# Rescheduling the last expert-weight split and the second-layer FFN weight split around the dispatch scatter and the first expert tile

A Trainium2 kernel in raw Bass, reviewed for correctness before it was run.

## The reference

~~~python
import numpy as np
import jax
import jax.numpy as jnp
def _softmax(x, axis=-1):
    return jax.nn.softmax(x, axis=axis)
def _gelu(x):
    return jax.nn.gelu(x, approximate=True)
def _silu(x):
    return jax.nn.silu(x)
def _sigmoid(x):
    return jax.nn.sigmoid(x)
def _layernorm(x, axis=-1, eps=1e-05):
    m = jnp.mean(x, axis=axis, keepdims=True)
    v = jnp.var(x, axis=axis, keepdims=True)
    return (x - m) / jnp.sqrt(v + eps)
def _scatter_add(tgt, idx, src, axis=0):
    return tgt.at[idx].add(src)
def _segment_sum(src, seg, n):
    return jax.ops.segment_sum(src, seg, n)
kernel_name = 'mk_adaln_d2_jaxref_r8_f9ac0c'
def setup_inputs(seed: int=0):
    np.random.seed(seed)
    _w = jnp.asarray
    def _L0_attn_setup():
        import jax, jax.numpy as jnp
        import numpy as np
        D_MODEL = 128
        D_K = 128
        LN_EPS = 1e-05
        key = jax.random.key(seed)
        k1, k2, k3 = jax.random.split(key, 3)
        B, N = (4, 1024)
        J = jax.random.normal(k1, (B, N, D_MODEL), dtype=jnp.float32)
        s = 1.0 / np.sqrt(D_MODEL)
        W_Q = jax.random.uniform(k2, (D_K, D_MODEL), jnp.float32, -s, s)
        W_K = jax.random.uniform(k3, (D_K, D_MODEL), jnp.float32, -s, s)
        gamma = jnp.ones((D_MODEL,), jnp.float32)
        beta = jnp.zeros((D_MODEL,), jnp.float32)
        return {'J': J, 'W_Q': W_Q, 'W_K': W_K, 'gamma': gamma, 'beta': beta}
    _L0_attn_in = _L0_attn_setup()
    def _L0_ffn_setup():
        import jax, jax.numpy as jnp
        import numpy as np
        NUM_EXPERTS = 8
        TOP_K = 2
        D = 128
        H = 4 * D
        B, S = (4, 256)
        key = jax.random.key(seed)
        ks = jax.random.split(key, 8)
        s = 0.02
        return {'x': jax.random.normal(ks[0], (B, S, D), dtype=jnp.float32), 'gate_w': jax.random.normal(ks[1], (NUM_EXPERTS, D), dtype=jnp.float32) * s, 'gate_b': jnp.zeros((NUM_EXPERTS,), dtype=jnp.float32), 'w1': jax.random.normal(ks[2], (NUM_EXPERTS, D, H), dtype=jnp.float32) * s, 'b1': jnp.zeros((NUM_EXPERTS, H), dtype=jnp.float32), 'w2': jax.random.normal(ks[3], (NUM_EXPERTS, H, D), dtype=jnp.float32) * s, 'b2': jnp.zeros((NUM_EXPERTS, D), dtype=jnp.float32)}
    _L0_ffn_in = _L0_ffn_setup()
    _L0_c = _w((lambda *s: np.random.randn(*s).astype(np.float32) * 0.05)(4, 128))
    _L0_wmod = _w((lambda *s: np.random.randn(*s).astype(np.float32) * 0.05)(128, 6 * 128) * 128 ** (-0.5))
    def _L1_attn_setup():
        import jax, jax.numpy as jnp
        import numpy as np
        HEADS = 16
        DIM_HEAD = 64
        ANCHORS = 64
        DIM = 128
        INNER = HEADS * DIM_HEAD
        SCALE = DIM_HEAD ** (-0.5)
        key = jax.random.key(seed)
        ks = jax.random.split(key, 5)
        b, n = (8, 512)
        x = jax.random.normal(ks[0], (b, n, DIM), dtype=jnp.float32)
        W_emb = jax.random.normal(ks[1], (2 * INNER, DIM), dtype=jnp.float32) * DIM ** (-0.5)
        W_anchor = jax.random.normal(ks[2], (ANCHORS, DIM_HEAD), dtype=jnp.float32) * DIM_HEAD ** (-0.5)
        W_out = jax.random.normal(ks[3], (DIM, INNER), dtype=jnp.float32) * INNER ** (-0.5)
        b_out = jnp.zeros((DIM,), dtype=jnp.float32)
        return {'x': x, 'W_emb': W_emb, 'W_anchor': W_anchor, 'W_out': W_out, 'b_out': b_out}
    _L1_attn_in = _L1_attn_setup()
    def _L1_ffn_setup():
        import jax, jax.numpy as jnp
        import numpy as np
        D_IN, D_HID = (128, 512)
        def _ternary(key, shape):
            return jax.random.randint(key, shape, -1, 2).astype(jnp.float32)
        def _tlin(x, w, s):
            return jnp.einsum('bsi,oi->bso', x, w) * s
        key = jax.random.key(seed)
        ks = jax.random.split(key, 12)
        inv = lambda fan: 1.0 / np.sqrt(fan).astype(np.float32)
        return {'x': jax.random.normal(ks[0], (4, 256, D_IN), dtype=jnp.float32), 'w1_w': _ternary(ks[1], (D_HID, D_IN)), 'w1_s': jax.random.uniform(ks[2], (D_HID,), dtype=jnp.float32) * inv(D_IN), 'w2_w': _ternary(ks[3], (D_HID, D_IN)), 'w2_s': jax.random.uniform(ks[4], (D_HID,), dtype=jnp.float32) * inv(D_IN), 'h1_w': _ternary(ks[5], (D_HID, D_HID)), 'h1_s': jax.random.uniform(ks[6], (D_HID,), dtype=jnp.float32) * inv(D_HID), 'h2_w': _ternary(ks[7], (D_HID, D_HID)), 'h2_s': jax.random.uniform(ks[8], (D_HID,), dtype=jnp.float32) * inv(D_HID), 'w3_w': _ternary(ks[9], (D_IN, D_HID)), 'w3_s': jax.random.uniform(ks[10], (D_IN,), dtype=jnp.float32) * inv(D_HID)}
    _L1_ffn_in = _L1_ffn_setup()
    _L1_c = _w((lambda *s: np.random.randn(*s).astype(np.float32) * 0.05)(4, 128))
    _L1_wmod = _w((lambda *s: np.random.randn(*s).astype(np.float32) * 0.05)(128, 6 * 128) * 128 ** (-0.5))
    _d = {'L0_attn_J': _L0_attn_in['J'], 'L0_attn_W_Q': _L0_attn_in['W_Q'], 'L0_attn_W_K': _L0_attn_in['W_K'], 'L0_attn_gamma': _L0_attn_in['gamma'], 'L0_attn_beta': _L0_attn_in['beta'], 'L0_ffn_gate_w': _L0_ffn_in['gate_w'], 'L0_ffn_gate_b': _L0_ffn_in['gate_b'], 'L0_ffn_w1': _L0_ffn_in['w1'], 'L0_ffn_b1': _L0_ffn_in['b1'], 'L0_ffn_w2': _L0_ffn_in['w2'], 'L0_ffn_b2': _L0_ffn_in['b2'], 'L0_c': _L0_c, 'L0_wmod': _L0_wmod, 'L1_attn_W_emb': _L1_attn_in['W_emb'], 'L1_attn_W_anchor': _L1_attn_in['W_anchor'], 'L1_attn_W_out': _L1_attn_in['W_out'], 'L1_attn_b_out': _L1_attn_in['b_out'], 'L1_ffn_w1_w': _L1_ffn_in['w1_w'], 'L1_ffn_w1_s': _L1_ffn_in['w1_s'], 'L1_ffn_w2_w': _L1_ffn_in['w2_w'], 'L1_ffn_w2_s': _L1_ffn_in['w2_s'], 'L1_ffn_h1_w': _L1_ffn_in['h1_w'], 'L1_ffn_h1_s': _L1_ffn_in['h1_s'], 'L1_ffn_h2_w': _L1_ffn_in['h2_w'], 'L1_ffn_h2_s': _L1_ffn_in['h2_s'], 'L1_ffn_w3_w': _L1_ffn_in['w3_w'], 'L1_ffn_w3_s': _L1_ffn_in['w3_s'], 'L1_c': _L1_c, 'L1_wmod': _L1_wmod}
    _x0 = _d['L0_attn_J']
    _d['L0_attn_J'] = jax.random.normal(jax.random.fold_in(jax.random.key(seed), 1), (4, 1024, 128), dtype=_x0.dtype)
    del _x0
    return _d
def reference(L0_attn_J, L0_attn_W_Q, L0_attn_W_K, L0_attn_gamma, L0_attn_beta, L0_ffn_gate_w, L0_ffn_gate_b, L0_ffn_w1, L0_ffn_b1, L0_ffn_w2, L0_ffn_b2, L0_c, L0_wmod, L1_attn_W_emb, L1_attn_W_anchor, L1_attn_W_out, L1_attn_b_out, L1_ffn_w1_w, L1_ffn_w1_s, L1_ffn_w2_w, L1_ffn_w2_s, L1_ffn_h1_w, L1_ffn_h1_s, L1_ffn_h2_w, L1_ffn_h2_s, L1_ffn_w3_w, L1_ffn_w3_s, L1_c, L1_wmod):
    def _L0_attn_ref(J, W_Q, W_K, gamma, beta):
        import jax, jax.numpy as jnp
        import numpy as np
        D_MODEL = 128
        D_K = 128
        LN_EPS = 1e-05
        Q = jnp.einsum('bnd,kd->bnk', J, W_Q)
        K = jnp.einsum('bnd,kd->bnk', J, W_K)
        M = jnp.einsum('bnk,bnd->bkd', K, J)
        J_new = jnp.einsum('bnk,bkd->bnd', Q, M) / jnp.sqrt(jnp.float32(D_K)) + J
        mu = jnp.mean(J_new, axis=-1, keepdims=True)
        var = jnp.mean(jnp.square(J_new - mu), axis=-1, keepdims=True)
        return (J_new - mu) * jax.lax.rsqrt(var + LN_EPS) * gamma + beta
    def _L0_ffn_ref(x, gate_w, gate_b, w1, b1, w2, b2):
        import jax, jax.numpy as jnp
        import numpy as np
        NUM_EXPERTS = 8
        TOP_K = 2
        D = 128
        H = 4 * D
        B, S = (4, 256)
        orig_shape = x.shape
        xf = x.reshape(-1, orig_shape[-1])
        gates = xf @ gate_w.T + gate_b
        weights, indices = jax.lax.top_k(gates, TOP_K)
        weights = jax.nn.softmax(weights, axis=-1)
        out = jnp.zeros_like(xf)
        for e in range(NUM_EXPERTS):
            w_e = jnp.sum(weights * (indices == e), axis=-1, keepdims=True)
            h = jax.nn.gelu(xf @ w1[e] + b1[e], approximate=False)
            out = out + w_e * (h @ w2[e] + b2[e])
        return out.reshape(orig_shape)
    def _L1_attn_ref(x, W_emb, W_anchor, W_out, b_out):
        import jax, jax.numpy as jnp
        import numpy as np
        HEADS = 16
        DIM_HEAD = 64
        ANCHORS = 64
        DIM = 128
        INNER = HEADS * DIM_HEAD
        SCALE = DIM_HEAD ** (-0.5)
        b, n, _ = x.shape
        emb = x @ W_emb.T
        qk, v = jnp.split(emb, 2, axis=-1)
        qk = qk.reshape(b, n, HEADS, DIM_HEAD).transpose(0, 2, 1, 3)
        v = v.reshape(b, n, HEADS, DIM_HEAD).transpose(0, 2, 1, 3)
        anchor_B = qk @ W_anchor.T * SCALE
        attn = jax.nn.softmax(anchor_B, axis=-1)
        s = jnp.sum(attn, axis=-2)
        recip = s ** (-1.0)
        recip = jnp.where(jnp.isinf(recip), 0.0, recip)
        out = jnp.einsum('bhna,bhnd->bhad', attn, v)
        out = recip[..., None] * out
        out = jnp.einsum('bhna,bhad->bhnd', attn, out)
        out = out.transpose(0, 2, 1, 3).reshape(b, n, INNER)
        return out @ W_out.T + b_out
    def _L1_ffn_ref(x, w1_w, w1_s, w2_w, w2_s, h1_w, h1_s, h2_w, h2_s, w3_w, w3_s):
        import jax, jax.numpy as jnp
        import numpy as np
        D_IN, D_HID = (128, 512)
        def _ternary(key, shape):
            return jax.random.randint(key, shape, -1, 2).astype(jnp.float32)
        def _tlin(x, w, s):
            return jnp.einsum('bsi,oi->bso', x, w) * s
        h = jax.nn.silu(_tlin(x, w1_w, w1_s)) * _tlin(x, w2_w, w2_s)
        h = jax.nn.gelu(_tlin(h, h1_w, h1_s), approximate=False)
        h = jax.nn.gelu(_tlin(h, h2_w, h2_s), approximate=False)
        return _tlin(h, w3_w, w3_s)
    x = L0_attn_J
    mod = (_silu(L0_c) @ L0_wmod).reshape(L0_c.shape[0], 6, 1, -1)
    sa, ca, ga, sb, cb, gb = (mod[:, 0], mod[:, 1], mod[:, 2], mod[:, 3], mod[:, 4], mod[:, 5])
    ga = (2 * (ga >= 0) - 1) * jnp.maximum(jnp.abs(ga), 0.25)
    gb = (2 * (gb >= 0) - 1) * jnp.maximum(jnp.abs(gb), 0.25)
    h = _layernorm(x, axis=-1) * (1 + ca) + sa
    x = x + ga * _L0_attn_ref(h, L0_attn_W_Q, L0_attn_W_K, L0_attn_gamma, L0_attn_beta)
    h = _layernorm(x, axis=-1) * (1 + cb) + sb
    x = x + gb * _L0_ffn_ref(h, L0_ffn_gate_w, L0_ffn_gate_b, L0_ffn_w1, L0_ffn_b1, L0_ffn_w2, L0_ffn_b2)
    mod = (_silu(L1_c) @ L1_wmod).reshape(L1_c.shape[0], 6, 1, -1)
    sa, ca, ga, sb, cb, gb = (mod[:, 0], mod[:, 1], mod[:, 2], mod[:, 3], mod[:, 4], mod[:, 5])
    ga = (2 * (ga >= 0) - 1) * jnp.maximum(jnp.abs(ga), 0.25)
    gb = (2 * (gb >= 0) - 1) * jnp.maximum(jnp.abs(gb), 0.25)
    h = _layernorm(x, axis=-1) * (1 + ca) + sa
    x = x + ga * _L1_attn_ref(h, L1_attn_W_emb, L1_attn_W_anchor, L1_attn_W_out, L1_attn_b_out)
    h = _layernorm(x, axis=-1) * (1 + cb) + sb
    x = x + gb * _L1_ffn_ref(h, L1_ffn_w1_w, L1_ffn_w1_s, L1_ffn_w2_w, L1_ffn_w2_s, L1_ffn_h1_w, L1_ffn_h1_s, L1_ffn_h2_w, L1_ffn_h2_s, L1_ffn_w3_w, L1_ffn_w3_s)
    return x
_drawn_inputs = setup_inputs
def setup_inputs(seed=0):
    import zlib
    import numpy as np
    out = dict(_drawn_inputs(seed))
    spreads = {'L0_attn_gamma': (1.0, 0.2),
     'L0_attn_beta': (0.0, 0.1),
     'L0_ffn_gate_b': (0.0, 0.1),
     'L0_ffn_b1': (0.0, 0.1),
     'L0_ffn_b2': (0.0, 0.1),
     'L1_attn_b_out': (0.0, 0.1)}
    factors = {}
    for name, (base, spread) in spreads.items():
        noise = np.random.default_rng([zlib.crc32(name.encode()), seed]).standard_normal(out[name].shape)
        drawn = base * np.exp(spread * noise) if base else spread * noise
        out[name] = jnp.asarray(drawn.astype(out[name].dtype))
    for name, factor in factors.items():
        out[name] = (out[name] * factor).astype(out[name].dtype)
    return out
~~~

## The kernel before

This version passed the check below.

Parts that the change does not touch are left out, as marked.

~~~python
import itertools
from contextlib import ExitStack
import concourse.bass as bass
from concourse import mybir
ALU = mybir.AluOpType
ACT = mybir.ActivationFunctionType
F32 = mybir.dt.float32
F32R = mybir.dt.float32r
I32 = mybir.dt.int32
U32 = mybir.dt.uint32
X = mybir.AxisListType.X
B, N, D = 4, 1024, 128
T = N // 128
G, GT = 2, 4
GW = GT * 128
E, HC = 8, 4
H, DH, A = 16, 64, 64
AC = H * A // 128
EPS = 1e-5
ACT_HI = (0, 2)
TOP_K = 2
REGION = B * N + GW
HW = GW // 2
WIDE, HALVES = B * N * TOP_K // GW, E - 1
NT = WIDE + HALVES
TILE_ORDER = [16, 0, 1, 17, 2, 3, 4, 18, 5, 6, 7, 19, 8, 9, 10, 20, 11, 12, 13, 21, 14, 15, 22]
DUMMY = E * REGION
LATE_LOADS = 10
REST_FROM = 4
NCOL = 9
C1A0, SA0, C1B0, SB0, GA1, GABO, C1B1, SB1, GBS3 = range(NCOL)
NROW = 5
R_GG, R_GBETA, R_GB0, R_C1A1, R_SA1 = range(NROW)
TINY = 2.938737e-39
TAKEN = -3.0e38
ROOT_BITS = 1597463007.0
PREP_STEPS, MAIN_STEPS = 12, 84
# ... lines 38 to 82 left out
def build(nc, ins, out):
    ctx = ExitStack()
    with ctx:
        def sb(name, shape, dt=F32):
            return ctx.enter_context(nc.sbuf_tensor(name, shape, dt))
        def sem(name):
            return ctx.enter_context(nc.semaphore(name))
# ... lines 90 to 116 left out
        unit = sb("unit", [128, NT])
        wgt = sb("wgt", [128, B, TOP_K, T])
        pos = sb("pos", [128, B, TOP_K, T], I32)
        xbase = sb("xbase", [128, NT], I32)
        ypos = sb("ypos", [128, B, TOP_K, T], I32)
        expert = sb("expert", [128, NT], I32)
        padrow = sb("padrow", [128, E], I32)
# ... lines 124 to 134 left out
        LNS = ("L0a", "L0i", "L0b", "L1a", "L1b")
# ... lines 136 to 145 left out
        best = sb("best", [128, 4, T])
        chosen = sb("chosen", [128, B, TOP_K, T, E])
        place = sb("place", [128, TOP_K, T, E])
        rank = sb("rank", [128, T, E])
        posf = sb("posf", [128, B, TOP_K, T])
        sel = sb("sel", [128, T, E], F32R)
        tot = sb("tot", [128, E], F32R)
# ... lines 153 to 171 left out
        parts = [at(f"parts{i}", 24 * i + 8, [128, 2, 2, 2, 512], F32R) for i in range(2)]
        ffn_raw = at("ffn_raw", 0, [128, 5632])
        w_emb = at("w_emb", 48, [128, H * 128])
        w_oa = at("w_oa", 94, [128, H, 128])
# ... lines 176 to 200 left out
        yT = at("yT", 90, [128, 2, GW])
        moved = at("moved", 64, [128, B * TOP_K * T, E])
        movedf = at("movedf", 66, [128, B * TOP_K * T])
        mseg = at("mseg", 67, [128, 8, 2 * E])
        mten = at("mten", 68, [128, 8, NT])
# ... lines 206 to 213 left out
        xb = at("xb", 72, [128, 2, T, 128])
        yb = at("yb", 80, [128, TOP_K, T, 128])
        ps = ctx.enter_context(nc.psum_tensor("ps", [128, 8, 512], F32))
        scratch = nc.dram_tensor("rows_by_batch", (B, NROW * 128), F32, kind="Internal").ap()
        wsplit = nc.dram_tensor("w_split", (E, 128, 2048), F32, kind="Internal").ap()
        disp = nc.dram_tensor("rows_by_expert", (DUMMY + GW, 128), F32, kind="Internal").ap()
        ydisp = nc.dram_tensor("y_by_expert", ((2 * WIDE + HALVES) * HW, 128), F32, kind="Internal").ap()
# ... lines 221 to 227 left out
        w_stored = [sem(f"w_stored{q}") for q in range(2)]
        scattered = [sem(f"scattered{b}") for b in range(2)]
        u_pool, u_silu = sem("consts_made"), sem("silu_made")
        pe_setup = Once(sem("pe_setup"), ["cols0", "raw0", "raw1", "ww", "rows", "cols", "rest"])
# ... lines 232 to 235 left out
        pool_lo = Once(sem("pool_lo"), [(0, i) for i in range(2)])
        f_hi, f_lo = Once(sem("f_hi"), range(4)), sem("f_lo")
        u_emb, u_anch, u_anch_hi, u_vout = (sem(n) for n in ("emb_made", "anch_made", "anch_hi", "vout_made"))
        pe_zT, pe_h0 = Once(sem("pe_zT"), bgs), Once(sem("pe_h0"), bgs)
# ... lines 240 to 250 left out
        POOL_ROOTS = {"L0a": 4, "L0i": 2, "L0b": 1}
# ... lines 252 to 324 left out
        REST_PARTS = [(fab, 0), (fh1, 0), (fh1, 1024), (fh2, 0), (fh2, 1024), (fy, 0)]
        HT_BANKS = (6, 7, 0, 0)
# ... lines 327 to 329 left out
        def all_gathered(s, b):
            return gathered[s], 16 * TOP_K * (len(span(s, 0)) + GT * b)
        sets = {(0, "ab"): 0, (0, "h1"): 1, (1, "ab"): 0, (0, "h2"): 2, (1, "h1"): 1, (1, "h2"): 0}
        set_free = {(0, "ab"): (pe_fin, ("O", 1)), (0, "h1"): (pe_fin, ("O", 1)),
# ... lines 334 to 336 left out
        FFN_BANKS = 6
        def ffn_bank(*job):
            return 2 + (ffn_outs.index(job) + 1) % FFN_BANKS
        def second_use(sems, i, n):
            return sems[i % 2], n * (i // 2 + 1)
        def z_done(b, g):
# ... lines 343 to 347 left out
        GATES, RANKS, COUNTS = slice(0, T * E), slice(T * E, 2 * T * E), slice(2 * T * E, 2 * T * E + E)
        L1_PARTS = [(fab, 0, 1024), (fh1, 1024, 2048), (fh2, 3072, 2048), (fy, 5120, 512)]
        def hset(s):
            return hid[:, s] if s < 2 else hidc[:, 0]
# ... lines 352 to 359 left out
        def _(sp):
# ... lines 361 to 392 left out
            for q in range(4):
# ... lines 394 to 398 left out
                if q == 2:
                    sp.wait_ge(*second_use(w_stored, 2, 16))
                    load(ffn_raw[:, :], ins["ffn"], l_ffn)
            sp.wait_ge(dve_meta, 1)
            sp.nop(nofuse=True)
# ... lines 404 to 418 left out
            def store_y(j):
                sp.wait_ge(*md_y.done(j))
                n, at_ = width(j) // 128, first_row(j)
                load(ydisp[at_:at_ + n * 128, :].rearrange("(p i) d -> p i d", i=n), ysb[:, j % 2, 0:n], y_stored[j % 2])
            for q in (2, 3):
                sp.wait_ge(*second_use(w_stored, q, 16))
            sp.wait_ge(dve_ypos, 1)
            for i in range(2):
# ... lines 427 to 429 left out
            for b in (B - 2, B - 1):
                sp.wait_ge(*second_use(scattered, b, TOP_K * T * 16))
            tile_rows(0)
            weights(1, 0)
# ... lines 434 to 465 left out
        def _(pool):
# ... lines 467 to 487 left out
            def scatter(b, part):
                pool.wait_ge(*act_h1.done((b, 1)))
                pool.wait_ge(*dve_pos.done(b))
                for t in part:
                    for k in range(TOP_K):
                        gp.indirect_dma_start(disp, bass.IndirectOffsetOnAxis(pos[:, b, k, t:t + 1].bitcast(U32), 0),
                                              h1[:, b % 2, t, :], None).then_inc(scattered[b % 2], 16)
            done = [0]
            def settled(ins_):
# ... lines 497 to 520 left out
            for i in range(2):
                gp.tensor_tensor(parts[0][:, :, i, 1, :], raw[0][:, i], f(parts[0][:, :, i, 0, :]), ALU.subtract)\
                    .then_inc(*pool_lo.raise_((0, i)))
            rstd("L0i", 1)
# ... lines 525 to 550 left out
            pool.wait_ge(y_stored[1], 16 * (NT // 2))
            places = [(t, k) for t in ts for k in range(TOP_K)]
            gather(0, places[0:8])
            prepared(0, 0)
# ... lines 555 to 596 left out
        def _(act):
# ... lines 598 to 604 left out
            def from_psum(bank, dst, ev, job, func=ACT.Copy, n=GW, **kw):
                sc.activation(dst, ps[:, bank, 0:n], func, **kw).then_inc(*ev.raise_(job))
            def expert_hi(q):
                act.wait_ge(*second_use(l_w, q, 32))
                if q >= 2:
                    act.wait_ge(*second_use(w_stored, q - 2, 16))
                copy(parts[q % 2][:, :, :, :, :].rearrange("p e w s n -> p w e s n")[:, :, :, 0, :], raw[q % 2][:, :, :, :])\
                    .then_inc(*w_hi.raise_(q))
# ... lines 613 to 641 left out
                copy(gs[:, :], ps[:, 1, 0:128]).then_inc(*act_gs.raise_(b))
            def h1T_out(b, g):
                act.wait_ge(*pe_zbT.done((b, g)))
                if b >= 2:
                    act.wait_ge(*pe_gate.done(b - 2))
                    act.wait_ge(*pe_h1.done((b - 2, 1)))
                from_psum(half_bank(g), h1T[:, b % 2, g, :], act_h1T, (b, g), ACT.Identity, scale=col(C1B0, b), bias=col(SB0, b))
            def h1_out(b, g):
                act.wait_ge(*pe_h1.done((b, g)))
                if b == 0:
                    act.wait_ge(l_scr, 2 * 16)
                if b >= 2:
                    act.wait_ge(*second_use(scattered, b - 2, TOP_K * T * 16))
                from_psum(half_bank(g), h1[:, b % 2, g * GT:(g + 1) * GT, :].rearrange("p t d -> p (t d)"), act_h1, (b, g))
            def tanh(b):
                act.wait_ge(*dve_gap.done(b))
                if b:
                    act.wait_ge(*dve_w.done(b - 1))
                sc.activation(th[:, :], gap[:, :], ACT.Tanh, scale=0.5).then_inc(*act_th.raise_(b))
            def raw_out(l):
                act.wait_ge(*pe_setup.done(f"raw{l}"))
                for j in range(2):
                    last = copy(mod[0:B, l, 3 * j:3 * j + 3, :].rearrange("p j d -> p (j d)"), ps[0:B, 2 + 2 * l + j, 0:384])
                last.then_inc(*act_raw.raise_(l))
            act.wait_ge(l_mod, 32)
            sc.activation(silu[:, :], silu[:, :], ACT.Silu).then_inc(u_silu, 1)
            act.wait_ge(u_pool, 5)
            load_table(ACT.Tanh)
            def first_half(b):
                for g in gs2:
                    h0T_out(b, g)
                for g in gs2:
                    h0_out(b, g)
                gram_out(b)
            raw_out(0)
            z_made(0)
            raw_out(1)
            act.wait_ge(*dve_setup.done("modt0"))
            first_half(0)
            expert_hi(0)
            z_made(1)
            first_half(1)
            z_made(2)
            act.wait_ge(*dve_setup.done("modt"))
            for b in bs:
                zb_made(b)
                for g in gs2:
                    h1T_out(b, g)
                for g in gs2:
                    h1_out(b, g)
                if b == 0:
                    z_made(3)
                tanh(b)
                if b + 2 < B:
                    first_half(b + 2)
                if b < B - 1:
                    expert_hi(b + 1)
            act.wait_ge(l_ffn, 16)
            for i, (w, at_, n) in enumerate(L1_PARTS):
                copy(w[:, 0, :], ffn_raw[:, at_:at_ + n]).then_inc(*f_hi.raise_(i))
            def x_hi(j):
                act.wait_ge(*mp_x.done(j))
                if j >= 2:
                    act.wait_ge(*mp_f.done((j - 2, HC - 1)))
                n = width(j)
                from_psum(0, hT[:, j % 2, 0, 0:n], ma_hi, j, n=n)
            def gelu(j, c):
                act.wait_ge(*mp_f.done((j, c)))
                if j:
                    act.wait_ge(*md_split.done((j - 1, c)))
                n, bias = width(j), b1sel[:, TILE_ORDER[j], c:c + 1]
                if c in ACT_HI:
                    if j >= 2:
                        act.wait_ge(*mp_s.done(j - 2))
                    sc.activation(ring[:, c, 0:n], ps[:, 2 + c, 0:n], ACT.Gelu, bias=bias)
                    from_psum(2 + c, hid[:, j % 2, c, 0, 0:n], ma_gelu, (j, c), ACT.Gelu, n, bias=bias)
                else:
                    from_psum(2 + c, ring[:, c, 0:n], ma_gelu, (j, c), ACT.Gelu, n, bias=bias)
            def y_out(j):
                act.wait_ge(*mp_s.done(j))
                if j >= 2:
                    act.wait_ge(*mp_y.done(j - 2))
                n, q = width(j), TILE_ORDER[j]
                from_psum(6 + j % 2, yT[:, j % 2, 0:n], ma_y, j, ACT.Identity, n, bias=b2sel[:, q:q + 1], scale=1.0)
            load_table(ACT.Gelu)
            act.wait_ge(f_lo, 4)
            act.wait_ge(dve_meta, 1)
            x_hi(0)
            for j in range(NT + 2):
                if j >= 2:
                    y_out(j - 2)
                for c in cs:
                    if j < NT:
                        gelu(j, c)
                    if c == 2 and j + 1 < NT:
                        x_hi(j + 1)
            def gates_scaled(b, s):
                act.wait_ge(*all_gathered(s, b))
                for t in span(s, b):
                    last = sc.activation(yb[:, 0, t, :], yb[:, 0, t, :], ACT.Copy, scale=wgt[:, b, 0, t:t + 1])
                last.then_inc(*act_y0.raise_(s))
            def hT_attn(b, s):
                bank, g, tok = hT_place(s, b)
                act.wait_ge(*pe_h2T.now(s, b))
                act.wait_ge(*pe_logits.before(T - 1, b))
                from_psum(bank, hTa[:, 0, g, tok], act_hT, s, n=128 * len(span(s, b)))
            def attnT_out(t, b):
                if t == 0:
                    act.wait_ge(*pe_ffn.before((1, "y"), b))
                for h in range(2):
                    act.wait_ge(*pe_attnT.now((t, h), b))
                    copy(attnT[:, 4 * h:4 * h + 4, t * 128:(t + 1) * 128],
                         ps[:, h, :].rearrange("p (k n) -> p k n", k=4)).then_inc(*act_attnT.raise_((t, h)))
            def hidden(g, part, b, midway=None):
                dst = hset(sets[g, part])
                def rounded_product(c):
                    if c == 0:
                        act.wait_ge(*set_free[g, part][0].now(set_free[g, part][1], b))
                    act.wait_ge(*dve_prod.now((g, c), b))
                    copy(dst[:, c, 0, :], ring[:, 2 * (c % 2) + 1, :]).then_inc(*act_hi.raise_((g, c)))
                for c in cs:
                    act.wait_ge(*pe_ffn.now((g, "a" if part == "ab" else part, c), b))
                    if part == "ab":
                        if c >= 2:
                            act.wait_ge(*dve_prod.now((g, c - 2), b))
                        else:
                            act.wait_ge(*(dve_split.now((0, "h1", 2 * c), b) if g else pe_fin.now(("C", 3), b)))
                        sc.activation(ring[:, 2 * (c % 2), :], ps[:, ffn_bank(g, "a", c), :], ACT.Silu,
                                      scale=fs[:, c:c + 1]).then_inc(*act_ffn.raise_((g, part, c)))
                        if c:
                            rounded_product(c - 1)
                        if c == HC - 1:
                            rounded_product(c)
                    else:
                        act.wait_ge(*dve_split.now({(0, "h1"): (0, "ab", 2 + c // 2), (0, "h2"): (1, "ab", 2 + c // 2),
                                                    (1, "h1"): (0, "h2", c), (1, "h2"): (1, "h1", c)}[g, part], b))
                        s = HC * (2 if part == "h1" else 3) + c
                        if c in ACT_HI:
                            if c == 0 and (g, part) in set_free:
                                act.wait_ge(*set_free[g, part][0].now(set_free[g, part][1], b))
                            sc.activation(ring[:, c, :], ps[:, ffn_bank(g, part, c), :], ACT.Gelu, scale=fs[:, s:s + 1])
                            sc.activation(dst[:, c, 0, :], ps[:, ffn_bank(g, part, c), :], ACT.Gelu, scale=fs[:, s:s + 1])\
                                .then_inc(*act_ffn.raise_((g, part, c)))
                        else:
# ... lines 786 to 874 left out
        def _(dve):
# ... lines 876 to 887 left out
            def tile_stats(own, srcs, to=stats):
                for i, s in enumerate(srcs):
                    last = v.bn_stats(to[:, i, :], s)
                settle_alone(own, last)
            def aggregated(own, k, at_, n, of=stats):
                for i in range(n):
                    last = v.bn_aggr(mv[k][:, at_ + i, :], of[:, i, :])
                settle(own, last)
                return v.tensor_scalar(ve[k][:, at_:at_ + n], mv[k][:, at_:at_ + n, 1], EPS, None, ALU.add)
            def norm_stats(own, k, at_, srcs):
                tile_stats(own, srcs)
                return aggregated(own, k, at_, len(srcs))
            def split(own, dst_hi, dst_lo, src, ev, job):
                settle(own, v.tensor_copy(dst_hi, src))
                v.tensor_tensor(dst_lo, src, f(dst_hi), ALU.subtract).then_inc(*ev.raise_(job))
            def over_e(ap):
                return ap.unsqueeze(2).broadcast_to([128, T, E])
# ... lines 905 to 920 left out
            def half_normalized(k, dst, job):
                for t in range(GT):
                    last = v.tensor_scalar(dst[:, 0, t, :], xa[:, 0, t, :], mv[k][:, t, 0:1], rs[k][:, 0, t:t + 1],
                                           ALU.subtract, ALU.mult)
                last.then_inc(*dve_z.raise_(job))
            def beta(b):
# ... lines 927 to 982 left out
            def choose(b):
# ... lines 984 to 988 left out
                for k, src in enumerate((gt, g2)):
# ... lines 990 to 993 left out
                    if k == 0:
                        settle(own, v.scalar_tensor_tensor(g2[:, :, :], chosen[:, b, 0], TAKEN, gt[:, :, :], ALU.mult, ALU.add))
                        settle(own, v.tensor_reduce(best[:, 2, :], g2[:, :, :], X, ALU.max))
                        if b:
                            dve.wait_ge(*act_th.done(b - 1))
                        v.tensor_tensor(gap[:, :], best[:, 0, :], best[:, 2, :], ALU.subtract).then_inc(*dve_gap.raise_(b))
                v.tensor_tensor(sel[:, :, :], chosen[:, b, 0], chosen[:, b, 1], ALU.add).then_inc(*dve_sel.raise_(b))
                dve.wait_ge(*dve_sel.done(b))
# ... lines 1002 to 1009 left out
            def positions(b):
# ... lines 1011 to 1015 left out
                settle(own, v.tensor_tensor(place[:, :, :, :], chosen[:, b],
                                            rank[:, :, :].unsqueeze(1).broadcast_to([128, TOP_K, T, E]), ALU.mult))
                settle(own, v.tensor_reduce(posf[:, b], place[:, :, :, :], X, ALU.add))
                v.tensor_copy(pos[:, b], posf[:, b]).then_inc(*dve_pos.raise_(b))
            SIZE, START, SHIFT, WIDE_AT, HALF_AT, PAST = 0, 1, 2, 3, 4, 5
            wide, half = slice(0, E), slice(E, 2 * E)
            def plan_tiles():
# ... lines 1023 to 1025 left out
                settle(own, v.tensor_copy(size[:, half], ps[:, 6, COUNTS]))
                v.tensor_scalar(size[:, wide], size[:, half], float(HW), None, ALU.subtract)
                settle_alone(own, v.tensor_tensor(padrow[:, :], size[:, half], erow[:, :], ALU.add))
                settle(own, v.tensor_tensor(mcmp[:, :, 0:E], size.unsqueeze(2).broadcast_to([128, 2 * E, E]),
                                            thr[:, :].unsqueeze(1).broadcast_to([128, 2 * E, E]), ALU.is_gt))
                settle(own, v.tensor_reduce(size, mcmp[:, :, 0:E], X, ALU.add))
                settle(own, v.tensor_tensor(size[:, half], size[:, half], size[:, wide], ALU.subtract))
                settle(own, v.tensor_tensor(mcmp[:, :, :], size.unsqueeze(1).broadcast_to([128, 2 * E, 2 * E]),
                                            upto[:, :, :], ALU.mult))
                ends, past = mseg[:, 6, :], mseg[:, PAST, 0:1]
                settle(own, v.tensor_reduce(ends, mcmp[:, :, :], X, ALU.add))
                settle(own, v.tensor_scalar(past, ends[:, E - 1:E], float(WIDE), float(WIDE), ALU.max, ALU.subtract))
                j_, at_, which = jv[:, 0:NT], mten[:, 0, :], mten[:, 1, :]
                settle(own, v.scalar_tensor_tensor(at_, j_, past, unit[:, :], ALU.subtract, ALU.max))
                settle(own, v.tensor_tensor(ended[:, :, :], over_j(ends, 2 * E),
                                            at_.unsqueeze(2).broadcast_to([128, NT, 2 * E]), ALU.is_le))
                settle(own, v.tensor_reduce(which, ended[:, :, :], X, ALU.add))
                settle(own, v.tensor_tensor(start, ends, size, ALU.subtract))
                v.tensor_copy(shift[:, wide], start[:, wide])
                settle(own, v.tensor_tensor(shift[:, half], start[:, half], size[:, wide], ALU.subtract))
                settle(own, v.scalar_tensor_tensor(shift.rearrange("p (a e) -> p a e", a=2),
                                                   shift.rearrange("p (a e) -> p a e", a=2), -float(GW),
# ... lines 1048 to 1053 left out
                settle(own, v.tensor_reduce(mten[:, 4, :], ended_at[:, :, :], X, ALU.add))
                settle(own, v.scalar_tensor_tensor(mten[:, 5, :], at_, float(GW), mten[:, 4, :], ALU.mult, ALU.add))
                settle(own, v.tensor_tensor(mten[:, 5, :], mten[:, 5, :], mten[:, 2, :], ALU.add))
                settle(own, v.tensor_tensor(mten[:, 3, :], which, mten[:, 3, :], ALU.subtract))
                v.tensor_scalar(mten[:, 5, :], mten[:, 5, :], float(DUMMY), None, ALU.min)
                settle(own, v.tensor_scalar(mten[:, 3, :], mten[:, 3, :], E - 1.0, None, ALU.min))
# ... lines 1060 to 1069 left out
            def y_positions():
                own = "rows"
                size, start, shift = mseg[:, SIZE, :], mseg[:, START, :], mseg[:, SHIFT, :]
                past, n = mseg[:, PAST, 0:1], B * TOP_K * T
                begin, step, from_, halves = mseg[:, WIDE_AT, wide], mseg[:, WIDE_AT, half], mseg[:, HALF_AT, wide], mseg[:, HALF_AT, half]
                settle(own, v.scalar_tensor_tensor(from_, size[:, wide], float(GW), erow[:, :], ALU.mult, ALU.add))
                settle(own, v.tensor_scalar(begin, start[:, half], past, float(WIDE), ALU.add, ALU.add))
                settle(own, v.scalar_tensor_tensor(halves, start[:, half], 2.0, begin, ALU.mult, ALU.min))
                settle(own, v.scalar_tensor_tensor(halves, halves, float(HW), from_, ALU.mult, ALU.subtract))
                settle(own, v.tensor_tensor(step, halves, shift[:, wide], ALU.add))
                posn = posf[:, :, :, :].rearrange("p b k t -> p (b k t)")
# ... lines 1081 to 1084 left out
                settle(own, v.tensor_tensor(moved[:, :, :], moved[:, :, :], over_n(step), ALU.mult))
                settle(own, v.tensor_tensor(moved[:, :, :], moved[:, :, :], over_n(shift[:, wide]), ALU.subtract))
                settle(own, v.tensor_tensor(moved[:, :, :], moved[:, :, :],
                                            chosen[:, :, :, :, :].rearrange("p b k t e -> p (b k t) e"), ALU.mult))
# ... lines 1089 to 1091 left out
            def remainders(q, i):
                dve.wait_ge(*w_hi.done(q))
                v.tensor_tensor(parts[q % 2][:, :, i, 1, :], raw[q % 2][:, i], f(parts[q % 2][:, :, i, 0, :]),
                                ALU.subtract).then_inc(*w_lo.raise_((q, i)))
            first_stats(0)
            first_sums(0)
# ... lines 1098 to 1122 left out
            dve.wait_ge(pool_rows, 1)
            v.tensor_copy(r_[:, R_GB0, :], mod[0:B, 0, 5, :]).then_inc(*dve_setup.raise_("rows1"))
            dve.wait_ge(*pe_setup.done("rows"))
            v.tensor_copy(first_rows[:, :, :].rearrange("p r d -> p (r d)"), ps[:, 6, 0:256])\
                .then_inc(*dve_setup.raise_("rows"))
            dve.wait_ge(*dve_setup.done("rows"))
            centred(0)
            norm_ready("L0a", 1)
            beta(0)
            inner_stats(0)
            first_sums(2, next_stats)
            residual_1(0)
            minus_mean("L0a", 2)
            second_stats(0)
            centred(1)
            dve.wait_ge(l_small, 8 * 16)
            dve.wait_ge(*pe_setup.done("cols"))
            pt = ps[:, 6, 0:6 * B].rearrange("p (j b) -> p b j", b=B)
            v.tensor_copy(modt[:, :, C1B0:GA1 + 1], pt[:, :, 0:3])
            v.tensor_scalar(modt[:, :, GABO], pt[:, :, 2], bout[:, :], None, ALU.mult)
            v.tensor_copy(modt[:, :, C1B1:SB1 + 1], pt[:, :, 3:5])
            v.tensor_scalar(modt[:, :, GBS3], pt[:, :, 5], fs[:, 4 * HC:4 * HC + 1], None, ALU.mult).then_inc(*dve_setup.raise_("modt"))
            settle("setup", v.tensor_copy(jv[:, :], ps[:, 6, 128:160]))
            norm_ready("L0b", 0)
            half_normalized("L0b", zb, "zb")
            v.tensor_scalar(order[:, :], jv[:, 0:E], -1.0, float(E), ALU.mult, ALU.add)
            v.tensor_scalar(erow[:, :], jv[:, 0:E], float(REGION), None, ALU.mult)
            v.tensor_scalar(tot[:, :], jv[:, 0:E], 0.0, None, ALU.mult).then_inc(*dve_setup.raise_("jv"))
            inner_stats(1)
            first_stats(3)
            first_sums(3)
            dve.wait_ge(*dve_setup.done("jv"))
            def both(q):
                for i in range(2):
                    remainders(q, i)
            choose(0)
            minus_mean("L0a", 3)
            residual_1(1, (0,))
            positions(0)
            residual_1(1, (1,))
            second_stats(1)
            norm_ready("L0b", 1)
            v.tensor_scalar(thr[:, :], jv[:, 0:E], float(GW), None, ALU.mult)
            settle("setup", v.tensor_scalar(unit[:, :], jv[:, 0:NT], 0.5, WIDE / 2.0, ALU.mult, ALU.add))
            v.tensor_tensor(unit[:, :], unit[:, :], jv[:, 0:NT], ALU.min)
            settle("setup", v.tensor_tensor(upto[:, :, :], jv[:, 0:2 * E].unsqueeze(1).broadcast_to([128, 2 * E, 2 * E]),
                                            jv[:, 0:2 * E].unsqueeze(2).broadcast_to([128, 2 * E, 2 * E]), ALU.is_le))
            for b in range(1, B):
                totals(b - 1)
                weights(b - 1)
                if b + 1 < B:
                    centred(b + 1)
                    beta(b + 1)
                    inner_stats(b + 1)
                    inverse_root("L0i", b + 1)
                for q in ((), (1,), (2, 3))[b - 1]:
                    both(q)
                choose(b)
                if b + 1 < B:
                    residual_1(b + 1)
                positions(b)
                if b + 1 < B:
                    second_stats(b + 1)
                    norm_ready("L0b", b + 1)
            totals(B - 1)
            weights(B - 1)
            plan_tiles()
            y_positions()
            v.tensor_copy(onehot[:, :], oh_f[:, :])
            v.memset(f(m32[:, :, :]), 0.0)
            for i in range(4):
                w, at_, n = L1_PARTS[i]
                dve.wait_ge(*f_hi.done(i))
                v.tensor_tensor(w[:, 1, :], ffn_raw[:, at_:at_ + n], f(w[:, 0, :]), ALU.subtract).then_inc(f_lo, 1)
            def x_lo(j):
                dve.wait_ge(*ma_hi.done(j))
                n = width(j)
                v.tensor_tensor(hT[:, j % 2, 1, 0:n], ps[:, 0, 0:n], f(hT[:, j % 2, 0, 0:n]), ALU.subtract)\
                    .then_inc(*md_lo.raise_(j))
            def split_expert(j, c):
                dve.wait_ge(*ma_gelu.done((j, c)))
                if j >= 2 and c == 0:
                    dve.wait_ge(*mp_s.done(j - 2))
                n = width(j)
                hi, lo = hid[:, j % 2, c, 0, 0:n], hid[:, j % 2, c, 1, 0:n]
                if c in ACT_HI:
                    v.tensor_tensor(lo, ring[:, c, 0:n], f(hi), ALU.subtract).then_inc(*md_split.raise_((j, c)))
                else:
                    split("experts", hi, lo, ring[:, c, 0:n], md_split, (j, c))
            def y_rows(j):
                dve.wait_ge(*mp_y.done(j))
                if j >= 2:
                    dve.wait_ge(*loaded(y_stored, j - 2))
                n = width(j)
                v.tensor_copy(ysb[:, j % 2].rearrange("p t d -> p (t d)")[:, 0:n], ps[:, 1, 0:n]).then_inc(*md_y.raise_(j))
            def rests(i):
                w, at_ = REST_PARTS[i]
                if i == 0:
                    dve.wait_ge(f_lo, 4)
                v.tensor_reduce(rest[:, i:i + 1], f(w[:, 1, at_:at_ + min(1024, w.shape[2] - at_)]), X, ALU.max,
                                apply_absolute_value=True).then_inc(u_rest, 1)
            x_lo(0)
            for j in range(NT + 2):
                for c in cs:
                    if j < NT:
                        split_expert(j, c)
                    if c == 2 and j + 1 < NT:
                        x_lo(j + 1)
                    if c == 2 and j >= 2:
                        y_rows(j - 2)
                if 0 <= j - REST_FROM < len(REST_PARTS):
                    rests(j - REST_FROM)
            def combine(b, s):
                own, t_, n = b, span_at(s, b), len(span(s, b))
                dve.wait_ge(*act_y0.now(s, b))
                for t in span(s, b):
                    last = v.scalar_tensor_tensor(yb[:, 0, t, :], yb[:, 1, t, :], wgt[:, b, 1, t:t + 1], yb[:, 0, t, :],
                                                  ALU.mult, ALU.add)
                settle(own, last)
                settle(own, v.tensor_tensor(yb[:, 0, t_, :], yb[:, 0, t_, :], over_tiles(R_GB0, b, n), ALU.mult))
                if b >= 2:
                    dve.wait_ge(out_stored[b % 2][s], 16 * (b // 2))
                v.tensor_tensor(xb[:, b % 2, t_, :], yb[:, 0, t_, :], xa[:, b, t_, :], ALU.add)\
                    .then_inc(*dve_comb.raise_(s))
                dve.wait_ge(*dve_comb.now(s, b))
                stats_of("L1a", s, b)
            def norm_tiles(k, g, b):
                return span(g, b) if k == "L1a" else range(g * GT, (g + 1) * GT)
            def stats_of(k, g, b):
                v.memset(pad[:, :], 0.0)
                ts_ = norm_tiles(k, g, b)
                norm_stats(b, k, ts_[0], [xb[:, b % 2, t, :] for t in ts_]).then_inc(*var[k].raise_(g))
            def normalized(k, g, b):
                dve.wait_ge(*root[k].now(g, b))
                for i, t in enumerate(norm_tiles(k, g, b)):
                    dst = hn[:, t, :] if k == "L1a" else misc[:, g, i * 128:(i + 1) * 128]
                    last = v.tensor_scalar(dst, xb[:, b % 2, t, :], mv[k][:, t, 0:1], rs[k][:, 0, t:t + 1],
                                           ALU.subtract, ALU.mult)
                last.then_inc(*norm[k].raise_(g))
            def residual(p, g, bank, b):
                x_ = xb[:, b % 2, g * GT:(g + 1) * GT, :]
                dve.wait_ge(*pe_res.now((p, g), b))
                v.tensor_tensor(x_, x_, ps[:, bank, :].rearrange("p (t d) -> p t d", t=GT), ALU.add)\
                    .then_inc(*dve_res.raise_((p, g)))
                if p == "A":
                    dve.wait_ge(*dve_res.now((p, g), b))
                    stats_of("L1b", g, b)
            def hT_attn(s, b):
                bank, g, tok = hT_place(s, b)
                dve.wait_ge(*act_hT.now(s, b))
                v.tensor_tensor(hTa[:, 1, g, tok], ps[:, bank, 0:128 * len(span(s, b))], f(hTa[:, 0, g, tok]), ALU.subtract)\
                    .then_inc(*dve_hTa.raise_(s))
            def hT_ffn(g, b):
                dve.wait_ge(*act_h3T.now(g, b))
                if g == 0:
                    dve.wait_ge(*pe_ffn.before((1, "b", HC - 1), b))
                split(b, hT[:, 0, g, :], hT[:, 1, g, :], misc[:, g, :], dve_hT, ("ffn", g))
            def neg_max(t, b):
# ... lines 1281 to 1304 left out
            def hidden(g, part, b, midway=None):
# ... lines 1306 to 1309 left out
                def remainder(c, slot):
                    v.tensor_tensor(dst[:, c, 1, :], ring[:, slot, :], f(dst[:, c, 0, :]), ALU.subtract)\
                        .then_inc(*dve_split.raise_((g, part, c)))
                def product_remainder(c):
# ... lines 1314 to 1344 left out
            dve.wait_ge(u_anch_hi, 1)
            v.tensor_tensor(anch[:, 1, :], a_raw[:, :], f(anch[:, 0, :]), ALU.subtract)\
                .then_inc(u_anch, 1)
            dve.wait_ge(u_emb, 3)
# ... lines 1349 to 1430 left out
        def _(pe):
# ... lines 1432 to 1520 left out
            pe.wait_ge(u_silu, 1)
            for j, at_ in enumerate((1, 0)):
                last = te.matmul(ps[:, 1, j * B:(j + 1) * B], wm[:, 0, at_ * 128:(at_ + 1) * 128], silu[:, 0:4],
                                 start=True, stop=True)
            last.then_inc(*pe_setup.raise_("cols0"))
# ... lines 1526 to 1550 left out
            pe.wait_ge(*dve_setup.done("rows"))
            for j, (l, at_) in enumerate([(0, 4), (0, 3), (1, 2), (1, 4), (1, 3), (1, 5)]):
                te.transpose(ps[:, 6, j * B:(j + 1) * B], mod[0:B, l, at_, :], ident[0:B, 0:B])
            pe.wait_ge(*dve_setup.done("consts"))
            te.matmul(ps[:, 6, 128:256], ones_r[:, :], ltri[:, :], start=True, stop=True).then_inc(*pe_setup.raise_("cols"))
# ... lines 1556 to 1701 left out
            def first_layer(g, b, all_):
                pe.wait_ge(*dve_hT.now(("ffn", g), b))
                for c in cs:
                    for k in "ab":
                        pe.wait_ge(*bank_read((g, k, c), b))
                        at_ = ("ab".index(k) * HC + c) * 128
                        three(ps[:, ffn_bank(g, k, c), :], lambda i: fab[:, i, at_:at_ + 128], lambda i: hT[:, i, g, :],
                              True, True, all_).then_inc(*pe_ffn.raise_((g, k, c)))
            def hidden_layer(g, part, w, src, b, all_, midway=None):
                x = hset(sets[g, src])
                for pair in range(2):
                    if pair and midway:
                        midway()
                    for kc in cs:
                        pe.wait_ge(*dve_split.now((g, src, kc), b))
                        for o in (2 * pair, 2 * pair + 1):
                            if kc == 0:
                                pe.wait_ge(*bank_read((g, part, o), b))
                            at_ = kc * 512 + o * 128
                            last_ = three(ps[:, ffn_bank(g, part, o), :], lambda i: w[:, i, at_:at_ + 128],
                                          lambda i: x[:, kc, i, :], kc == 0, kc == HC - 1, all_)
                            if kc == HC - 1:
# ... lines 1724 to 1829 left out
def kernel(**inputs):
# ... lines 1831 to 1862 left out
    aps = {k: nc.dram_tensor(f"in_{k}", a.shape, mybir.dt.from_np(a.dtype), kind="ExternalInput").ap()
           for k, a in arrays.items()}
    out = nc.dram_tensor("out_x", (B, N, D), F32, kind="ExternalOutput").ap()
# ... lines 1866 to 1869 left out
~~~

## The change

The change shortens the path from the last batch's routing to the first expert tile. The hi/lo split of the fourth pair of expert weights moves behind batch 3's routing on ScalarE and VectorE, so positions and scatter for that batch start sooner. The remainders of the second layer's FFN weights now run after the scatter has landed, two before `x_lo(0)` and two after it. ScalarE evacuates the first expert tile before it waits for all four remainders.

~~~diff
--- before.py
+++ after.py
@@ -693,10 +693,11 @@
                     z_made(3)
                 tanh(b)
                 if b + 2 < B:
                     first_half(b + 2)
-                if b < B - 1:
+                if b < 2:
                     expert_hi(b + 1)
+            expert_hi(3)
             act.wait_ge(l_ffn, 16)
             for i, (w, at_, n) in enumerate(L1_PARTS):
                 copy(w[:, 0, :], ffn_raw[:, at_:at_ + n]).then_inc(*f_hi.raise_(i))
             def x_hi(j):
@@ -723,11 +724,11 @@
                     act.wait_ge(*mp_y.done(j - 2))
                 n, q = width(j), TILE_ORDER[j]
                 from_psum(6 + j % 2, yT[:, j % 2, 0:n], ma_y, j, ACT.Identity, n, bias=b2sel[:, q:q + 1], scale=1.0)
             load_table(ACT.Gelu)
-            act.wait_ge(f_lo, 4)
             act.wait_ge(dve_meta, 1)
             x_hi(0)
+            act.wait_ge(f_lo, 4)
             for j in range(NT + 2):
                 if j >= 2:
                     y_out(j - 2)
                 for c in cs:
@@ -1174,27 +1175,24 @@
                     centred(b + 1)
                     beta(b + 1)
                     inner_stats(b + 1)
                     inverse_root("L0i", b + 1)
-                for q in ((), (1,), (2, 3))[b - 1]:
+                for q in ((), (1,), (2,))[b - 1]:
                     both(q)
                 choose(b)
                 if b + 1 < B:
                     residual_1(b + 1)
                 positions(b)
                 if b + 1 < B:
                     second_stats(b + 1)
                     norm_ready("L0b", b + 1)
+            both(3)
             totals(B - 1)
             weights(B - 1)
             plan_tiles()
             y_positions()
             v.tensor_copy(onehot[:, :], oh_f[:, :])
             v.memset(f(m32[:, :, :]), 0.0)
-            for i in range(4):
-                w, at_, n = L1_PARTS[i]
-                dve.wait_ge(*f_hi.done(i))
-                v.tensor_tensor(w[:, 1, :], ffn_raw[:, at_:at_ + n], f(w[:, 0, :]), ALU.subtract).then_inc(f_lo, 1)
             def x_lo(j):
                 dve.wait_ge(*ma_hi.done(j))
                 n = width(j)
                 v.tensor_tensor(hT[:, j % 2, 1, 0:n], ps[:, 0, 0:n], f(hT[:, j % 2, 0, 0:n]), ALU.subtract)\
@@ -1220,9 +1218,17 @@
                 if i == 0:
                     dve.wait_ge(f_lo, 4)
                 v.tensor_reduce(rest[:, i:i + 1], f(w[:, 1, at_:at_ + min(1024, w.shape[2] - at_)]), X, ALU.max,
                                 apply_absolute_value=True).then_inc(u_rest, 1)
+            def ffn_remainders(parts_):
+                for i in parts_:
+                    w, at_, n = L1_PARTS[i]
+                    dve.wait_ge(*f_hi.done(i))
+                    v.tensor_tensor(w[:, 1, :], ffn_raw[:, at_:at_ + n], f(w[:, 0, :]), ALU.subtract).then_inc(f_lo, 1)
+            dve.wait_ge(*second_use(scattered, B - 1, TOP_K * T * 16))
+            ffn_remainders((0, 1))
             x_lo(0)
+            ffn_remainders((2, 3))
             for j in range(NT + 2):
                 for c in cs:
                     if j < NT:
                         split_expert(j, c)
~~~

## The check

The check is the build for the chip, then a run in the instruction-level simulator with its race detector on. The run must end, and the outputs must be finite and agree with the reference within bounds. The ways it can end:

A. it passes
B. a data race: two accesses to the same memory (SBUF, PSUM or DRAM) that nothing orders, a PSUM bank conflict among them
C. a semaphore race: a wait that different increments can meet, or an increment or clear that is not ordered with a wait and can change what the wait sees
D. deadlock or hang: instructions wait on each other for ever, whether the build finds the cycle, the simulator stops, or the run times out
E. NaN or inf turns up in an output or on the way
F. wrong values: finite, but they differ from the reference by more than the check allows
G. a read of memory that was never written or still holds another tile's data, or an access out of bounds
H. the build refuses the kernel: no space, an operand or instruction that the hardware rules do not allow, or a check of the builder such as low-precision accumulation
I. the chip stops the program with an error

## The review, before the run

**Fourth expert pair.** ScalarE now calls `expert_hi(1)` and `expert_hi(2)` after batches 0 and 1, and `expert_hi(3)` after the loop, so `w_hi` is still raised in the order 0, 1, 2, 3. VectorE runs `both(1)`, `both(2)`, `both(3)` in the same order. `expert_hi(3)` waits for `l_w[1]` ≥ 64 and `w_stored[1]` ≥ 16. Both concern earlier transfers and do not need `both(3)`.

**Cycle through batch 3.** ScalarE's `tanh(3)` needs `dve_gap.done(3)` and `dve_w.done(2)`. VectorE raises `dve_gap` for batch 3 in `choose(3)` and `dve_w` for batch 2 in `weights(2)`, both ahead of `both(3)`. So ScalarE reaches `expert_hi(3)`, and `both(3)` is then released. No cycle.

**parts and raw.** `ffn_raw` occupies 0 to 22 KiB of the arena and `parts[0]` 8 to 24. The load of `ffn_raw` sits behind `second_use(w_stored, 2, 16)`, which is `w_stored[0]` ≥ 32, so pair 2 has been stored. `parts[1]` starts at 32 KiB and is clear of it. The later `for q in (2, 3)` waits still cover the DRAM read of pair 3.

**New scatter wait.** `second_use(scattered, B - 1, TOP_K * T * 16)` is `scattered[1]` ≥ 2·8·16·2 = 512. Batches 1 and 3 each add 256, so only the complete set meets it. SP already waits for the same value. Scatter 3 needs `act_h1` and `dve_pos`, both raised earlier, so VectorE does not wait on itself. The wait also keeps two-SBUF-input subtractions away from the scatter; the SBUF page of the Trainium skill says such instructions contend with GpSimd reads.

**First-tile handshake.** `x_lo(0)` waits for `ma_hi`, which comes from `x_hi(0)`. ScalarE needs `f_lo` = 4 only after `x_hi(0)`, while remainders 2 and 3 follow `x_lo(0)`. Leaving the old wait in place would have deadlocked; moving it breaks that cycle. `x_hi(0)` needs `mp_x(0)`, hence SP's `tile_rows(0)`, which depends on `dve_ypos`, the weight stores and the scatter. No shown SP line waits for `f_lo`.

**Counts on f_lo.** Four increments, one per entry of `L1_PARTS`, all from VectorE in order. The waits for 4 are in ScalarE before the tile loop and in `rests(0)`. `f_hi` is raised before `load_table`, so both remainder groups can start.

**Expert buffers.** `gelu` writes `ring` and `hid` after `f_lo` = 4, so any overlap with `ffn_raw` stays protected. `split_expert` follows `ma_gelu`. Bias tiles are read only after that same wait.

**PSUM.** `x_hi(0)` and `x_lo(0)` read bank 0, ordered by `ma_hi`. The moved remainders touch no PSUM. Expert matmuls into banks 2 to 5 may start earlier, but the VectorE planning reads shown use bank 6 and finish before `dve_ypos`.

**Least trusted place.** `x_hi(0)` and `x_lo(0)` write `hT[:, 0]` while VectorE may still have `ffn_raw` to read. This is safe only if `hT` is outside 0 to 22 KiB; its declaration is not shown. An overlap would give an unordered write against the remainders' reads, and `x_lo(0)` would damage the source of parts 2 and 3. The old wait may have guarded `hid` or `ring` alone, and the split around `x_lo(0)` makes sense only if `hT` is disjoint.

Two smaller layout questions are alike. The `f_hi` copies no longer follow `both(3)`, so `fab`, `fh1`, `fh2` and `fy` must not share `raw[1]`. `oh_f` must not share `hT`. The FFN weights live into the second layer, and the ScalarE copies already ran without waiting for pair 3's store, so sharing with that area is unlikely.

**Numerics.** The same subtractions run on the same operands. Shapes, dtypes and indices are unchanged.

Chances: A 0.76, B 0.11, C 0.02, D 0.05, E 0.01, F 0.03, G 0.01, H 0.01, I 0.00.

Forecast: A.

## The result

The version passed the check. It also gave the right result on a Trainium2 chip.

## An earlier try

An earlier version of this change failed with a semaphore race:

~~~text
SemaphoreRace: DVE (I-4026) waits for semaphore $120 scattered1 >= 464, which can be met by Pool (I-1191) (incremented it to 272), Pool (I-1194) (incremented it to 288), Pool (I-1197) (incremented it to 304), Pool (I-1200) (incremented it to 320), Pool (I-1203) (incremented it to 336), Pool (I-1206) (incremented it to 352), Pool (I-1209) (incremented it to 368), Pool (I-1212) (incremented it to 384), Pool (I-1215) (incremented it to 400), Pool (I-1218) (incremented it to 416), Pool (I-1221) (incremented it to 432), Pool (I-1224) (incremented it to 448), Pool (I-1227) (incremented it to 464) and also by Pool (I-1200) (incremented it to 320), Pool (I-1203) (incremented it to 336), Pool (I-1206) (incremented it to 352), Pool (I-1209) (incremented it to 368), Pool (I-1212) (incremented it to 384), Pool (I-1215) (incremented it to 400), Pool (I-1218) (incremented it to 416), Pool (I-1221) (incremented it to 432), Pool (I-1224) (incremented it to 448), Pool (I-1227) (incremented it to 464), Pool (I-1230) (incremented it to 480), Pool (I-1233) (incremented it to 496), Pool (I-1236) (incremented it to 512): on hardware the wait may pass after either.
~~~

From that version to this one:

~~~diff
--- before.py
+++ after.py
@@ -1218,19 +1218,19 @@
                 if i == 0:
                     dve.wait_ge(f_lo, 4)
                 v.tensor_reduce(rest[:, i:i + 1], f(w[:, 1, at_:at_ + min(1024, w.shape[2] - at_)]), X, ALU.max,
                                 apply_absolute_value=True).then_inc(u_rest, 1)
             def ffn_remainders(parts_):
                 for i in parts_:
                     w, at_, n = L1_PARTS[i]
                     dve.wait_ge(*f_hi.done(i))
                     v.tensor_tensor(w[:, 1, :], ffn_raw[:, at_:at_ + n], f(w[:, 0, :]), ALU.subtract).then_inc(f_lo, 1)
-            dve.wait_ge(scattered[1], (2 * TOP_K * T - 3) * 16)
+            dve.wait_ge(*second_use(scattered, B - 1, TOP_K * T * 16))
             ffn_remainders((0, 1))
             x_lo(0)
             ffn_remainders((2, 3))
             for j in range(NT + 2):
                 for c in cs:
                     if j < NT:
                         split_expert(j, c)
                     if c == 2 and j + 1 < NT:
                         x_lo(j + 1)
~~~

## Which parts matter

Each of these was run through the same check:

- the change without its part at lines 727 to 730 (from `act.wait_ge(f_lo, 4)`) of the kernel before: deadlocked ("DeadlockException: Deadlock detected! / simulate(): machine quiescent with 41 timeline(s) still parked — deadlock: /   core 0 I-1239: parked on SemWait { wait: SyncWait { sync_type: semaphore, id: 186, ant_name: Some("y_stored0"), wait_mode: sem_ge_imm, wait_value: Some(192), wait_reg: None }, receive_overhead_ns: 8 }")
- the change without its part at lines 1193 to 1196 (from `for i in range(4):`) of the kernel before: failed with a data race ("RaceCondition: Single-core race (core 0) / WRITE(fab) without proper synchronization with prior op WRITE(fab) which is DVE instruction #507, but this WRITE is only synchronized with DVE instructions through #503. / Prior Instruction I-4026 : DVE TensorTensor wait:S[f_hi]>=1 out=[dt.float32r@fab_set+1024:[[2048, 128], [1, 1024]]] in=[dt.float32@ffn_raw_59_set:[[5632, 128], [1, 1024]], dt.float32@fab_set:[[2048, 128], [1, 1024]]] op=AluOpType.subtract  update:S[f_lo]++1")
- the change without its part at lines 1224 to 1225 (from `x_lo(0)`) of the kernel before: deadlocked ("DeadlockException: Deadlock detected! / simulate(): machine quiescent with 17 timeline(s) still parked — deadlock: /   core 0 I-1239: parked on SemWait { wait: SyncWait { sync_type: semaphore, id: 186, ant_name: Some("y_stored0"), wait_mode: sem_ge_imm, wait_value: Some(192), wait_reg: None }, receive_overhead_ns: 8 }")

## Why

**The first-tile handshake decides most.** VectorE runs `ffn_remainders((0, 1))`, then `x_lo(0)`, then `ffn_remainders((2, 3))`. `x_lo(0)` opens with `dve.wait_ge(*ma_hi.done(j))`, and ScalarE raises `ma_hi` for tile 0 in `x_hi(0)`. ScalarE now calls `x_hi(0)` first and only then meets `act.wait_ge(f_lo, 4)`. So `ma_hi` arrives, `x_lo(0)` runs, the last two remainders bring `f_lo` to 4, and the tile loop starts.

The run without the part at lines 727 to 730 shows the slip. There ScalarE stops at `act.wait_ge(f_lo, 4)`, ahead of `x_hi(0)` in its code. VectorE has raised `f_lo` to 2 and stops in `x_lo(0)`, ahead of the two remainders that would raise it to 4. ScalarE waits for VectorE's later remainders, and VectorE waits for ScalarE's later `x_hi(0)`. The message prints a wait on `y_stored0` for 192, which is 16 × 12, the even tiles among 23. That wait is a victim downstream: no y tile is ever stored.

**Count on `f_lo`.** Each of the four entries of `L1_PARTS` adds one, and both printed waits ask for 4. The run without the part at lines 1224 to 1225 loses the new remainder calls while the old loop is gone. `f_lo` then stays below 4, ScalarE stops ahead of the tile loop, and the same `y_stored0` wait is printed.

**The remainders must run once.** With the old loop at lines 1193 to 1196 kept, each `w[:, 1, :]` is written twice by VectorE. The detector reported the second write of `fab` as unordered with the first. The new copy's waits are on `f_hi` and `scattered[1]`; neither waits for the earlier VectorE write. `f_lo` would also have reached 4 from the first copies alone.

**Value on `scattered[1]`.** Batches 1 and 3 each issue `TOP_K * T` = 16 scatters, each adding 16. `h1_out` for batch 3 waits for 256, so batch 1's scatters have landed before those of batch 3. The final value is 512, and `second_use(scattered, B - 1, TOP_K * T * 16)` asks for exactly that, so every scatter must have landed. The earlier try asked for (2·2·8 − 3)·16 = 464, which is 13 of batch 3's 16 scatters. The race message lists 272 to 464 and also 320 to 512 as sets that meet it. The full count removes the choice.

**Fourth expert pair.** Both sides moved. VectorE's `both(3)` follows `choose(3)` and `positions(3)`; ScalarE's `expert_hi(3)` follows `tanh(3)`. `tanh(3)` needs `dve_gap` from `choose(3)` and `dve_w` from `weights(2)`, both ahead of `both(3)`. Had only `expert_hi(3)` moved, VectorE would stop at `both(3)` ahead of `choose(3)`, while ScalarE would stop at `tanh(3)` ahead of `expert_hi(3)`. That is a deadlock by reading; not run.

**Buffers.** `ffn_raw` is loaded behind `w_stored[0]` ≥ 32, after pair 2's store. `hT` receives writes from `x_hi(0)` and `x_lo(0)` while VectorE still has parts of `ffn_raw` to read. The detector was silent, so no unordered overlap occurred in the checked run.

**Not settled.** The address of `hT` is not printed. The wait on `scattered[1]` is probably for timing, since the version before ran the remainders without it; the change without that wait was not run. The move of the fourth pair was not run separately.

## On a chip

A simulator pass does not by itself fix the order in which scatters complete on a chip: the DMA page of the Trainium skill says a transfer's engines finish independently and only the full count means the data has landed, which the wait for 512 respects. This version did give the right result on a Trainium2 chip. Whether the new order is faster rests on nothing shown.

## The review in hindsight

The forecast was right. The deciding step was the handshake: "Leaving the old wait in place would have deadlocked; moving it breaks that cycle." The run without that part deadlocked. The count "512. Batches 1 and 3 each add 256, so only the complete set meets it" is the property the earlier try lacked at 464.

One sentence was loose. "The wait also keeps two-SBUF-input subtractions away from the scatter" treats the scatter as a GpSimd instruction that reads SBUF, which nothing shown settles. The SBUF page that the review cites says `tensor_tensor` did not appear to stall DMA in its probe, and infers that descriptor generation needs the write interface. This concerns timing only and did not bear on the verdict.

The 0.11 on a data race rested mainly on where `hT` lies, which the printed lines cannot settle.

## What to carry to other kernels

When work is moved across a handshake between two engines, write both engines' orders side by side and move the waits on both sides together; leaving the ScalarE half of this change out deadlocked. When a semaphore counts several scatters in flight, wait for the full total, because a partial count can be met by different subsets. When work is moved, remove the old copy: here a second write of the same buffer by the same engine without a wait was reported as a race. In a deadlock report, look past the printed wait, which may only be downstream of the cycle.
